# A change to a kernel

A Trainium2 kernel in raw Bass. Each change is traced through the code before it is run; then its result is given, and at the end why.

## The inputs

From the reference program:

~~~python
kernel_name = 'mk_gnn_ffn_d4_gnn_r32_24a8f5'
~~~

The reference program's inputs, by name, type and shape:

~~~text
x: float32 [3125, 256]
src: int32 [50000]
dst: int32 [50000]
edge_attr_64: float32 [50000, 64]
L0_gnn_W_fc: float32 [256, 256]
L0_gnn_W_e: float32 [64, 256]
L0_gnn_attn_h: float32 [8, 32]
L0_gnn_attn_e: float32 [8, 32]
L0_gnn_attn_t: float32 [8, 32]
L0_gnn_bias: float32 [8, 32]
L0_ffn_Wr: float32 [256, 8]
L0_ffn_br: float32 [8]
L0_ffn_W1: float32 [8, 256, 256]
L0_ffn_b1: float32 [8, 256]
L0_ffn_g1: float32 [8, 256]
L0_ffn_be1: float32 [8, 256]
L0_ffn_m1: float32 [8, 256]
L0_ffn_v1: float32 [8, 256]
L0_ffn_W2: float32 [8, 256, 256]
L0_ffn_b2: float32 [8, 256]
L0_ffn_g2: float32 [8, 256]
L0_ffn_be2: float32 [8, 256]
L0_ffn_m2: float32 [8, 256]
L0_ffn_v2: float32 [8, 256]
L0_ffn_Wo: float32 [8, 256, 256]
L0_ffn_bo: float32 [8, 256]
L1_gnn_Wq: float32 [256, 256]
L1_gnn_bq: float32 [256]
L1_gnn_Wk: float32 [256, 256]
L1_gnn_bk: float32 [256]
L1_gnn_Wv: float32 [256, 256]
L1_gnn_bv: float32 [256]
L1_gnn_Ws: float32 [256, 256]
L1_gnn_bs: float32 [256]
L1_gnn_Wl: float32 [3, 256, 256]
L1_gnn_bl: float32 [3, 256]
L1_gnn_Wr: float32 [3, 256, 256]
L1_gnn_gamma: float32 [3, 256]
L1_gnn_beta: float32 [3, 256]
L1_gnn_alpha_res: float32 []
L1_ffn_Wg: float32 [256, 8]
L1_ffn_bg: float32 [8]
L1_ffn_bias: float32 [8]
L1_ffn_W1: float32 [8, 256, 512]
L1_ffn_b1: float32 [8, 512]
L1_ffn_W2: float32 [8, 512, 256]
L1_ffn_b2: float32 [8, 256]
L2_gnn_W: float32 [256, 256]
L2_gnn_att_src: float32 [4, 64]
L2_gnn_att_dst: float32 [4, 64]
L2_gnn_bias: float32 [256]
L2_ffn_router_w: float32 [8, 256]
L2_ffn_w1: float32 [8, 256, 256]
L2_ffn_b1: float32 [8, 256]
L2_ffn_w2: float32 [8, 256, 256]
L2_ffn_b2: float32 [8, 256]
L3_gnn_W_in: float32 [256, 256]
L3_gnn_b_in: float32 [256]
L3_gnn_W_u0: float32 [320, 256]
L3_gnn_b_u0: float32 [256]
L3_gnn_W_u1: float32 [320, 256]
L3_gnn_b_u1: float32 [256]
L3_gnn_W_ro: float32 [256, 256]
L3_gnn_b_ro: float32 [256]
L3_ffn_W_fx: float32 [256, 512]
L3_ffn_b_fx: float32 [512]
L3_ffn_W_x: float32 [256, 512]
L3_ffn_b_x: float32 [512]
L3_ffn_W_slice: float32 [64, 64]
L3_ffn_b_slice: float32 [64]
L3_ffn_W_q: float32 [64, 64]
L3_ffn_W_k: float32 [64, 64]
L3_ffn_W_v: float32 [64, 64]
L3_ffn_W_out: float32 [512, 256]
L3_ffn_b_out: float32 [256]
L3_ffn_temperature: float32 [1, 8, 1, 1]
~~~

## The kernel

This version passes the check below. Parts that the changes do not touch are left out, as marked.

~~~python
from contextlib import ExitStack
import numpy as np
import concourse.bass as bass
from concourse import mybir
ALU = mybir.AluOpType
ACT = mybir.ActivationFunctionType
F32 = mybir.dt.float32
F32R = mybir.dt.float32r
BF16 = mybir.dt.bfloat16
I32 = mybir.dt.int32
U32 = mybir.dt.uint32
AX_X = mybir.AxisListType.X
ds = bass.ds
P = 128
N = 3125
NT = -(-N // P)
NP_ = NT * P
E = 50000
D = 256
KD = D // P
EA = 64
STEPS = 416
# ... lines 23 to 28 left out
ER, EC = 125, E // 125
BIG = 1.0e30
NE = 8
CH = 5
TOK = CH * P
assert STEPS >= ROWS - 1 + NT - 1 and NT % CH == 0
AC = 272
# ... lines 36 to 41 stand in the diff
CN = NT * P
CB = P * CN
LOOPS = STEPS // W
GP = Q * P
# ... lines 46 to 49 left out
class Order:
    def __init__(self, eng, sem, start=0):
        self.eng, self.sem, self.at = eng, sem, start
    def then(self, ins):
        ins.then_inc(self.sem, 1)
        self.at = self.at + 1
        return ins
    def wait(self):
        self.eng.wait_ge(self.sem, self.at)
    def link(self, ins):
        self.then(ins)
        self.wait()
class Phase:
    def __init__(self, nc):
        self.nc, self.ctx, self.sems = nc, ExitStack(), []
    def __enter__(self):
        return self
    def sem(self, name):
        s = self.nc.alloc_semaphore(name + "_" + str(self.nc.next_id()))
        self.sems.append(s)
        return s
    def sb(self, name, shape, dt):
        return self.ctx.enter_context(self.nc.sbuf_tensor(name + "_" + str(self.nc.next_id()), shape, dt))
    def ps(self, name, shape, dt=F32):
        return self.ctx.enter_context(self.nc.psum_tensor(name + "_" + str(self.nc.next_id()), shape, dt))
# ... lines 75 to 83 left out
        sb, ps, sem = ph.sb, ph.ps, ph.sem
# ... lines 85 to 97 left out
        first = sb("first", [P, NT], F32)
# ... lines 99 to 110 left out
        loaded, consts, counted, summed, done, own, stored, gown = (
            sem(x) for x in ("loaded", "consts", "counted", "summed", "done", "own", "stored", "gown"))
# ... lines 113 to 180 left out
            def _(pe):
                pe.wait_ge(counted, 1)
                nc.tensor.matmul(cnt_ps[:], ones[0:ER, :], cnt[:], start=True, stop=True).then_inc(summed, 1)
def slot_tables(nc, g):
    with Phase(nc) as ph:
        sb, ps, sem = ph.sb, ph.ps, ph.sem
# ... lines 187 to 193 left out
        same = sb("same", [SPG, GROUPS, P], BF16)
        cut = sb("cut", [SPG, GROUPS, P], BF16)
# ... lines 196 to 200 left out
        turned = ps("turned", [P, 2, 512])
        loaded, own, tabbed, turn, taken, sent, sames, fr, loc_out, row_in = (sem(x) for x in (
            "loaded", "own", "tabbed", "turn", "taken", "sent", "sames", "fr", "loc_out", "row_in"))
# ... lines 204 to 206 left out
            def _(pool):
                for q in range(GROUPS):
                    nc.gpsimd.indirect_dma_start(
                        out=ids_i[:, q, :, :].rearrange("p c l -> p (c l)"), out_offset=None, in_=g.ins["ids"],
                        in_offset=bass.IndirectOffsetOnAxis(ap=g.row_b[:, q:q + 1], axis=0)).then_inc(loaded, 16)
# ... lines 212 to 287 left out
        sb, sem = ph.sb, ph.sem
        self.nc, self.g = nc, g
        self.src_i, self.dst_i, self.lo_i, self.tile_i = (sb(n, [ER, EC], I32) for n in ("src_i", "dst_i", "lo_i", "tile_i"))
        self.src, self.dst, self.lo, self.tile, self.row, self.first, self.part = (
            sb(n, [ER, EC], F32) for n in ("src", "dst", "lo", "tile", "row", "first", "part"))
        self.ends_i, self.ends = sb("ends_i", [P, 2, ROWS], I32), sb("ends", [P, 2, ROWS], F32)
        self.same = sb("same", [P, ROWS], BF16)
        self.loaded, self.own, self.cleared, self.xin, self.rows_in, self.ends_in, self.flagged, self.same_out = (
            sem(x) for x in ("loaded", "own", "cleared", "xin", "rows_in", "ends_in", "flagged", "same_out"))
# ... lines 297 to 317 left out
        src, dst, lo, tile, row, first, part = self.src, self.dst, self.lo, self.tile, self.row, self.first, self.part
# ... lines 319 to 361 left out
def node_rows(nc, g, srcs, w_drams, cols, bias, sinks, ln=False, xn=None, xt=None, relu_add=None, heads=None, puts=(0, 0), early=(), feed=None,
              pairs=None, route=None):
    S = len(srcs)
# ... lines 365 to 369 left out
    with Phase(nc) as ph:
        sb, ps, sem = ph.sb, ph.ps, ph.sem
# ... lines 372 to 383 left out
        w_in, own, rows_set, var_set, std_set, turned, taken, multiplied, summed, evacuated, stored = (sem(x) for x in (
# ... lines 385 to 389 left out
        weighed = sb("weighed", [P, KD, D], F32) if per_head else None
        loads = 16 * (len(w_drams) + (1 if bias is not None else 0))
        stores = [(res, table) for _, _, res, table in sinks if table is not None]
# ... lines 393 to 400 left out
        with nc.Block() as block:
            if puts[1]:
                @block.gpsimd
                def _(pool):
                    put_counts(nc, g, pool, *puts)
            elif feed is not None and feed.fetches:
                @block.gpsimd
                def _(pool):
                    feed.fetch(pool)
# ... lines 410 to 416 stand in the diff
                    sp.dma_start(w[:, s_, :, c0:c0 + wd.shape[1]], by_partition(wd)).then_inc(w_in, 16)
                for q, att in enumerate(per_head):
                    sp.dma_start(head_rows[q][:], att.partition_broadcast(P)).then_inc(head_in, 16)
                if bias is not None:
# ... lines 421 to 431 stand in the diff
                if stores:
                    sp.wait_ge(stored, 16 * len(stores) * (NT // CH))
                if pairs is not None:
                    pairs.store(sp)
                if loads:
                    sp.wait_ge(w_in, loads)
            @block.vector
            def _(dve):
# ... lines 440 to 450 left out
                def center(i):
# ... lines 452 to 456 left out
                    for j in range(CH):
                        n = i * CH + j
                        v.tensor_scalar(normal(n), srcs[0][:, n, :], mv[:, b, j, 0:1], rstd[:, b, j:j + 1],
                                        ALU.subtract, ALU.mult).then_inc(rows_set, 1)
# ... lines 461 to 596 left out
def loaded(nc, engine, row, at, n, top):
    _, values = nc.values_load_multi_w_load_instructions(
        row[0:1, ds(at, n)], engines=(engine,), min_val=0, max_val=top,
        skip_runtime_bounds_check_because="the step tables are clamped to this range where they are made")
    return values
class Ring:
    def __init__(self, nc, ph, g, name, width):
        self.nc, self.g = nc, g
        self.rows = ph.sb(f"{name}_rows", [P, W, width], F32)
        self.got = [ph.sem(f"{name}_got{b}") for b in range(Q)]
    def program(self, pool, table, used, at, kept=None):
# ... lines 608 to 617 left out
def edge_sum(nc, g, table, acc, extra, heads=0):
    X = extra.shape[2] if extra is not None else 0
    C = D + X
    with Phase(nc) as ph:
        sb, ps, sem = ph.sb, ph.ps, ph.sem
        ring = Ring(nc, ph, g, "edge", D)
# ... lines 624 to 628 left out
        zeroed, sel_set, extra_set, msg_set, summed, added, far_set = (sem(x) for x in (
            "zeroed", "sel_set", "extra_set", "msg_set", "summed", "added", "far_set"))
# ... lines 631 to 646 left out
            def _(sp):
                for n in range(STEPS // Q if table is None else 0):
                    b = n % Q
                    if n >= Q:
                        sp.wait_ge(msg_set, n - Q + 1)
                    sp.dma_start(ring.rows[:, b * Q:(b + 1) * Q, :].rearrange("p j d -> p (j d)"), g.slot_rows[n]
                                 ).then_inc(ring.got[b], 16)
# ... lines 654 to 726 left out
        sb, ps, sem = ph.sb, ph.ps, ph.sem
        ring = Ring(nc, ph, g, "logit", width)
# ... lines 729 to 737 left out
        sel_set, made, read, own, merged, dumped = (sem(x) for x in ("sel_set", "made", "read", "own", "merged", "dumped"))
# ... lines 739 to 741 left out
        dump = sb("dump", [ER, EC], F32) if pairs else None
# ... lines 743 to 748 left out
            def _(pool):
                if pairs:
                    nc.gpsimd.iota(dump[:].rearrange("p (b j) -> p b j", j=BK), [[0, NB], [1, BK]], (NT + 1) * CB, BK,
                                   allow_small_or_imprecise_dtypes=True).then_inc(dumped, 1)
                ring.program(pool, table, read, lambda n: n + DEEP + 1, kept)
# ... lines 754 to 874 left out
        sb, ps, sem = ph.sb, ph.ps, ph.sem
# ... lines 876 to 885 left out
        first = sb("first", [P, STEPS], F32)
        shrink = sb("shrink", [P, STEPS], F32)
        lower = sb("lower", [P, 2, CS], F32)
        cut = sb("cut", [CS, NCH, P], BF16)
        whole = sb("whole", [CS, NCH], F32)
# ... lines 891 to 902 left out
        sel_set, made, read, copied, weighed, summed, added = (sem(x) for x in (
            "sel_set", "made", "read", "copied", "weighed", "summed", "added"))
        turned, chained, own, lowered, raised, shrunk, flipped, far_set = (sem(x) for x in (
            "turned", "chained", "own", "lowered", "raised", "shrunk", "flipped", "far_set"))
# ... lines 907 to 925 left out
            def _(sp):
                sp.dma_start(cut[:], g.cut_slots[0:SLOTS].rearrange("(c r l) -> r c l", r=CS, l=P)).then_inc(cut_in, 16)
                for n in range(NG):
                    b = n % Q
                    if n >= Q:
                        sp.wait_ge(sel_set, n - Q + 1)
                    sp.dma_start(locs[:, b, :], g.loc_slots[n * GP:(n + 1) * GP].partition_broadcast(P)).then_inc(locs_in[b], 16)
# ... lines 933 to 993 left out
                def add(k, tile):
                    dve.wait_ge(shrunk, 2 * (k // CS) + 2)
                    dve.wait_ge(added, k)
                    dve.wait_ge(summed, k + 1)
                    to = acc[:, ds(tile, 1), 0:C].rearrange("p a c -> p (a c)")
                    v.scalar_tensor_tensor(to, to, shrink[:, k:k + 1], ps_s[:, k % 3, 0:C], ALU.mult, ALU.add).then_inc(added, 1)
# ... lines 1000 to 1141 left out
    def __init__(self, nc, ph, g):
        self.nc, self.g = nc, g
        self.rows = ph.sb("late_rows", [P, W, D], F32)
        self.got = [ph.sem(f"late_got{b}") for b in range(Q)]
        self.kept = [ph.sem(f"late_kept{b}") for b in range(Q)]
# ... lines 1147 to 1163 left out
        sb, ps, sem = ph.sb, ph.ps, ph.sem
# ... lines 1165 to 1171 left out
        lane = sb("lane", [P, NT, H], F32)
# ... lines 1173 to 1177 left out
        ready, laned, thirds, sel_set, far_set, from_set, made, chosen, parted, copied, summed, read, spread = (sem(x) for x in (
            "ready", "laned", "thirds", "sel_set", "far_set", "from_set", "made", "chosen", "parted", "copied", "summed", "read", "spread"))
        with nc.Block() as block:
            @block.gpsimd
            def _(pool):
                nc.gpsimd.iota(lane[:], [[1, NT], [0, H]], 0, 0, allow_small_or_imprecise_dtypes=True).then_inc(laned, 1)
                for n in range(gathers):
                    late.gather(pool, n)
# ... lines 1186 to 1273 left out
                def add(n):
                    both = ps_b[:, n % 2, :].rearrange("p (j c) -> p j c", c=P)
                    v.tensor_copy(second[:, n * Q:n * Q + Q, :], both[:, :, H:2 * H])
                    dve.wait_ge(parted, n + 1)
                    if n >= 2:
                        dve.wait_ge(read, n - 1)
                    v.tensor_tensor(total[:, n % 2, :, :], part[:, n % 2, :, :], both[:, :, 0:H], ALU.add).then_inc(summed, 1)
# ... lines 1281 to 1315 left out
def late_sum(nc, g, late, have, acc, extra, heads):
    X = extra.shape[2]
# ... lines 1318 to 1321 left out
    place, at = [], [0, 0]
# ... lines 1323 to 1326 left out
        sb, ps, sem = ph.sb, ph.ps, ph.sem
# ... lines 1328 to 1333 left out
        zeroed, sel_set, extra_set, msg_v, msg_p, summed, added, far_set = (sem(x) for x in (
            "zeroed", "sel_set", "extra_set", "msg_v", "msg_p", "summed", "added", "far_set"))
# ... lines 1336 to 1435 left out
    S = L * P
    B4 = -(-L // 4)
    with Phase(nc) as ph:
        sb, ps, sem = ph.sb, ph.ps, ph.sem
        lp = sb("lp", [P, L, C, H], F32)
        lt = sb("lt", [CH_, S], F32)
        cut = sb("cut", [CH_, S + 1], BF16)
# ... lines 1443 to 1446 left out
        over = sb("over", [1, 2, H, C], F32)
# ... lines 1448 to 1452 left out
        cut_in, own, laid, turned, kept, ended, lined, carried, begun, topped, back, taken = (sem(x) for x in (
            "cut_in", "own", "laid", "turned", "kept", "ended", "lined", "carried", "begun", "topped", "back", "taken"))
# ... lines 1455 to 1457 left out
                def _(pool):
                    put_counts(nc, g, pool, *puts)
            if late is not None:
                @block.gpsimd
                def _(pool):
                    for n in range(*gathers):
                        late.gather(pool, n)
# ... lines 1465 to 1547 left out
        sb, ps, sem = ph.sb, ph.ps, ph.sem
# ... lines 1549 to 1559 left out
        based, used, summed, sel_set, whole, halved, combined, rectified, turned, taken, made, split, spread, final = (sem(x) for x in (
            "based", "used", "summed", "sel_set", "whole", "halved", "combined", "rectified", "turned", "taken", "made", "split", "spread", "final"))
# ... lines 1562 to 1575 left out
            def _(pool):
                nc.gpsimd.iota(behind[:], [[-P, NT]], 0, 0, allow_small_or_imprecise_dtypes=True).then_inc(based, 1)
# ... lines 1578 to 1689 left out
        turn, loaded = ph.sem("turn"), ph.sem("loaded")
        with nc.Block() as block:
            @block.sync
            def _(sp):
                for out, in_ in loads:
                    sp.dma_start(out, in_).then_inc(loaded, 16)
                if loads:
                    sp.wait_ge(loaded, 16 * len(loads))
# ... lines 1698 to 1719 left out
    order = []
# ... lines 1721 to 1726 left out
    at = {k: n for n, k in enumerate(inner)}
# ... lines 1728 to 1731 left out
        sb, ps, sem = ph.sb, ph.ps, ph.sem
        hid = [sb(f"hid{l}", [P, 2, dims[l + 1] // P, TOK], F32) for l in range(L)]
        b_out = sb("b_out", [P, NE, D], F32)
# ... lines 1735 to 1737 left out
        ps_y = ps("ps_y", [P, 4, 512])
        b_in, made, shaped, made_y, added, stored, wc_in, based = (sem(x) for x in (
            "b_in", "made", "shaped", "made_y", "added", "stored", "wc_in", "based"))
        with nc.Block() as block:
            @block.sync
            def _(sp):
                sp.dma_start(b_out[:].rearrange("p e d -> p (e d)"), row_bc(b_last.rearrange("e d -> (e d)"))).then_inc(b_in, 16)
                for e in range(NE):
                    sp.wait_ge(w_in[e], 16 * (L + 1))
            @block.gpsimd
            def _(pool):
                put_counts(nc, g, pool, PUT1, PUT2)
# ... lines 1750 to 1827 left out
            def _(sp):
                for to, of in pairs:
                    sp.dma_start(to, of).then_inc(out, 16)
                sp.wait_ge(out, 16 * len(pairs))
# ... lines 1832 to 1835 left out
        sb = ph.sb
# ... lines 1837 to 1860 left out
        edge_sum(nc, g, None, tail.acc, weights, heads=8)
# ... lines 1862 to 1869 left out
def ffn0(nc, g, tail):
    with Phase(nc) as ph:
        sb = ph.sb
# ... lines 1873 to 1878 left out
        w_in = [ph.sem(f"w_in{e}") for e in range(NE)]
        node_rows(nc, g, [g.x], [(g.ins["L0_ffn_Wr"], 0, 0)], NE, g.ins["L0_ffn_br"], [(0, NE, w, None)], ln=True, xt=xt, puts=(PUT0, PUT1),
                  early=[(ws[l][:, e, :, :], by_partition(mats[l][e]), w_in[e]) for e in range(NE) for l in range(3)], feed=tail)
# ... lines 1882 to 1891 left out
        bulk(nc, steps + [("v", lambda v: v.tensor_copy(g.deg[:], tail.acc[:, :, D + 8]))], loads=[(vec[q][:], (g.ins["L0_ffn_vec1"], g.ins["L0_ffn_vec2"])[q]) for q in range(2)])
        experts(nc, g, xt, [(g.ins["L0_ffn_W1"], ACT.Relu, vec[0][:, 1, :, :], vec[0][:, 0, :, :]),
# ... lines 1894 to 1902 stand in the diff
        self.picked = sb("picked", [P, 2, CH, NE], F32)
        self.m1, self.idx = sb("m1", [P, NT], F32), sb("idx", [P, CH], F32)
        self.region = sb("region", [P, NE], F32)
# ... lines 1906 to 1916 stand in the diff
            sem(x) for x in ("rows_in", "own", "chosen", "counted", "ranked", "placed", "apart", "raised"))
    def load(self, sp):
        for to, of in zip(self.rows, self.bias_rows):
# ... lines 1920 to 1929 left out
    def pick(self, dve, i):
        v, o = self.nc.vector, self.o
        at = slice(i * CH, i * CH + CH)
        w, oh, oh2, eq, rest = self.w[:, at, :], self.oh[:, at, :], self.oh2[:, at, :], self.eq, self.rest
        wide = lambda a: a.unsqueeze(2).broadcast_to([P, CH, NE])
        across = lambda a: a.unsqueeze(1).broadcast_to([P, CH, NE])
        iota = across(self.g.lane[:, 0:NE])
        def largest(of, top, hot):
            o.link(v.tensor_reduce(top, of, AX_X, ALU.max))
            o.link(v.tensor_tensor(eq[:], of, wide(top), ALU.is_lt))
            o.link(v.scalar_tensor_tensor(eq[:], eq[:], 100.0, iota, ALU.mult, ALU.add))
            o.link(v.tensor_reduce(self.idx[:], eq[:], AX_X, ALU.min))
            o.link(v.tensor_tensor(hot, iota, wide(self.idx[:]), ALU.is_equal))
# ... lines 1943 to 1948 stand in the diff
    def count(self, pe, i, ps_n):
# ... lines 1950 to 1955 left out
    def rank(self, dve, i, ps_n):
        v, o = self.nc.vector, self.o
        at = slice(i * CH, i * CH + CH)
        dve.wait_ge(self.counted, i + 1)
        for j in range(CH):
            n = i * CH + j
            o.link(v.tensor_tensor(self.run[:, n + 1, :], self.run[:, n, :], ps_n[:, 128 + j * NE:128 + (j + 1) * NE], ALU.add))
        o.link(v.tensor_tensor(self.place[:], ps_n[:, 0:CH * NE].rearrange("p (t e) -> p t e", e=NE), self.run[:, at, :], ALU.add))
        for c, hot in enumerate((self.oh, self.oh2)):
# ... lines 1965 to 1971 stand in the diff
                for c in range(2):
                    self.nc.gpsimd.indirect_dma_start(
                        out=self.g.moe_x, out_offset=bass.IndirectOffsetOnAxis(ap=self.into[:, c, t:t + 1], axis=0),
                        in_=xn[:, t, :], in_offset=None).then_inc(self.placed, 16)
    def exponent(self, act):
        act.wait_ge(self.apart, 1)
        self.nc.scalar.activation(self.slots.w1[:], self.slots.w1[:], ACT.Exp).then_inc(self.raised, 1)
    def list_tiles(self, dve):
        v, o, w0, w1 = self.nc.vector, self.o, self.slots.w0, self.slots.w1
        v.tensor_sub(w1[:], w1[:], self.m1[:]).then_inc(self.apart, 1)
        o.link(v.tensor_sub(self.many[:], self.run[:, NT, :], self.region[:]))
        o.link(v.tensor_scalar(self.many_i[:], self.many[:], float(P - 1), None, ALU.add))
# ... lines 1984 to 2009 stand in the diff
def routed_experts(nc, g, xn, w_first, func, b1, wl, b_out, w_in, LOADS, route, skip=False):
    F = w_first.shape[2]
    M = F // P
    R = 3
    eid = route.eid
    TOP = (NE * NT + NE - 1) * P
# ... lines 2016 to 2022 stand in the diff
        ps_t = ps("ps_t", [P, R, 512])
        ps_h = ps("ps_h", [P, R, 512])
        ps_y = ps("ps_y", [P, 2, 512])
# ... lines 2026 to 2033 stand in the diff
            @block.sync
            def _(sp):
                def load(j, row):
                    sp.dma_start(xs[:, j, :], g.moe_x[ds(row, P), :]).then_inc(xs_in[j], 16)
                def load_first(j, e):
                    sp.dma_start(wf[:, j, :, :], w_first[ds(e, 1), :, :].rearrange("a (k p) c -> p (a k) c", p=P)).then_inc(wf_in[j], 16)
                es = loaded(nc, mybir.EngineType.SP, eid, 0, R, NE - 1)
# ... lines 2041 to 2043 left out
                sp.wait_ge(route.placed, 16 * 2 * NT)
                for j in range(R):
                    load(j, rows[j])
                with nc.sync.Fori(0, ES // R - 1) as i:
                    es = loaded(nc, mybir.EngineType.SP, eid, i * R + R, R, NE - 1)
# ... lines 2049 to 2054 stand in the diff
            @block.tensor
            def _(pe):
                pe.sem_inc(made, R)
                pe.sem_inc(made_y, R)
                def turn(i, j):
                    i, j = at(i, j)
                    pe.wait_ge(xs_in[j], i * 16 + 16)
                    pe.wait_ge(taken, i * R + j + 1)
# ... lines 2063 to 2065 left out
                def first(i, j):
                    i, j = at(i, j)
                    pe.wait_ge(wf_in[j], i * 16 + 16)
                    pe.wait_ge(taken, i * R + j + 1 + R)
                    pe.wait_ge(shaped, i * R + j + 1)
# ... lines 2071 to 2076 left out
                def last(i, j, e):
                    pe.wait_ge(shaped, i * R + j + 1 + R)
                    pe.wait_ge(added, i * R + j + 1 + (2, 0, 1)[j])
# ... lines 2080 to 2082 left out
                    ins.then_inc(made_y, 1)
# ... lines 2084 to 2091 left out
                pe.wait_ge(w_in, LOADS)
# ... lines 2093 to 2099 left out
            def _(act):
                a = nc.scalar
                act.sem_inc(taken, R)
                act.sem_inc(shaped, R)
                def take(i, j):
# ... lines 2105 to 2107 left out
                    a.activation(xs_t[:, j, :, :].rearrange("p k n -> p (k n)"), ps_t[:, j, 0:D], ACT.Copy).then_inc(taken, 1)
                def shape(i, j, e):
                    i, j = at(i, j)
                    act.wait_ge(made, i * R + j + 1 + R)
                    act.wait_ge(made_y, i * R + j + 1)
                    for m in range(M):
# ... lines 2114 to 2190 stand in the diff
    def __init__(self, nc, ph, g, hv, top):
        self.nc, self.g, self.hv, self.top = nc, g, hv, top
# ... lines 2193 to 2198 stand in the diff
            self.nc.gpsimd.indirect_dma_start(
                out=self.top[:, n, :], out_offset=None, in_=self.g.seg_rows,
                in_offset=bass.IndirectOffsetOnAxis(ap=self.g.seg_end[:, n:n + 1], axis=0)).then_inc(self.found[n // CH], 16)
    def finish(self, dve, i):
        dve.wait_ge(self.found[i], CH * 16)
        at = self.hv[:, i * CH:(i + 1) * CH, :]
        self.nc.vector.tensor_tensor(at, at, self.top[:, i * CH:(i + 1) * CH, :], ALU.add).then_inc(self.finished, 1)
        dve.wait_ge(self.finished, i + 1)
class EdgeRows:
    fetches = False
    def __init__(self, nc, ph, g, bias):
        self.nc, self.g, self.of = nc, g, bias
        self.acc = ph.sb("acc", [P, NT, AC], F32)
        self.bias = ph.sb("bias", [P, D], F32)
# ... lines 2213 to 2218 stand in the diff
        if i == 0:
            self.o = Order(dve, self.own)
# ... lines 2221 to 2223 left out
        at = slice(i * CH, i * CH + CH)
# ... lines 2225 to 2229 left out
        dve.sem_inc(self.finished, 1)
class LoopRows:
    fetches = False
    def __init__(self, nc, ph, g, bias):
        self.nc, self.g, self.of = nc, g, bias
        self.acc = ph.sb("acc", [P, NT, AC], F32)
        self.hw = ph.sb("hw", [P, NT, D], F32)
        self.cols = ph.sb("cols", [P, NT, 8], F32)
        self.bias = ph.sb("bias", [P, D], F32)
# ... lines 2239 to 2244 stand in the diff
            self.o = Order(dve, self.own)
            dve.wait_ge(self.bias_in, 16)
        at = slice(i * CH, i * CH + CH)
# ... lines 2248 to 2255 left out
        dve.sem_inc(self.finished, 1)
def gnn1(nc, g):
    with Phase(nc) as ph:
        sb = ph.sb
        acc = sb("acc", [P, NT, D + 1], F32)
        with Phase(nc) as p2:
            q = p2.sb("q", [P, NT, D], F32)
            with Phase(nc) as p3:
                k, own = p3.sb("k", [P, NT, D], F32), p3.sb("own", [P, NT, D], F32)
                v_ = acc[:, :, 0:D]
                node_rows(nc, g, [g.x], [(g.ins["L1_gnn_Wq"], 0, 0), (g.ins["L1_gnn_Wk"], 0, D), (g.ins["L1_gnn_Wv"], 0, 2 * D), (g.ins["L1_gnn_Ws"], 0, 3 * D)],
                          4 * D, g.ins["L1_gnn_b"], [(0, D, q, None), (D, 2 * D, k, g.tab_kv[:, 0:D]), (2 * D, 3 * D, v_, g.tab_kv[:, D:2 * D]), (3 * D, 4 * D, own, g.tab_own)],
                          ln=True, puts=(PUT2, EC))
# ... lines 2269 to 2303 left out
        mean_layers(nc, g, h, acc[:, :, 0:D], rdeg, wlr, bl)
def ffn1(nc, g, mix):
# ... lines 2306 to 2318 stand in the diff
        hw, cols, acc = tail.hw, tail.cols, tail.acc
        a_s = sb("a_s", [P, NT, 4], F32)
# ... lines 2321 to 2328 left out
        with Phase(nc) as p2:
            logits, shift, loop_e = (p2.sb(n, [P, STEPS, 4], F32) for n in ("logits", "shift", "loop_e"))
# ... lines 2331 to 2343 left out
        end = sb("end", [P, NT, 1], F32)
# ... lines 2345 to 2353 left out
                  ("v", lambda v: v.reciprocal(den, den))])
def ffn2(nc, g, mix, tail):
# ... lines 2356 to 2368 stand in the diff
    with Phase(nc) as ph:
        sb, ps, sem = ph.sb, ph.ps, ph.sem
# ... lines 2371 to 2374 left out
        run = sb("run", [P, Q, KD, GP], F32)
        back = sb("back", [P, W, D], F32)
# ... lines 2377 to 2382 left out
        w_in, zeroed, made, turned, ran, returned, taken = (sem(x) for x in (
            "w_in", "zeroed", "made", "turned", "ran", "returned", "taken"))
        with nc.Block() as block:
# ... lines 2386 to 2397 left out
            def _(sp):
                for h in range(2):
                    sp.dma_start(w[h * EA:(h + 1) * EA, :], w_dram).then_inc(w_in, 16)
# ... lines 2401 to 2503 left out
def ffn3(nc, g):
    H, G, C = 8, 64, 64
    M = H // 2
# ... lines 2507 to 2550 left out
            def _(pool):
                nc.gpsimd.memset(wsl[:], 0.0).then_inc(clear, 1)
                nc.gpsimd.iota(real[:], [[1, 1]], (NT - 1) * P, 1, allow_small_or_imprecise_dtypes=True).then_inc(placed, 1)
# ... lines 2554 to 2571 left out
            def _(act):
                for k in range(KD):
                    act.wait_ge(turned, k + 1)
                    nc.scalar.activation(wx_t[:, k, :, :].rearrange("p m n -> p (m n)"), ps_w[:, k, :], ACT.Copy).then_inc(taken, 1)
# ... lines 2576 to 2646 left out
                def keep(t):
                    act.wait_ge(tmade, t + 1)
                    a.activation(wt[:, :, t * P:(t + 1) * P], ps_t[:].rearrange("p (m n) -> p m n", m=M), ACT.Copy).then_inc(ttaken, 1)
# ... lines 2650 to 2662 left out
                def add(t):
                    dve.wait_ge(lmade, t + 1)
                    if t >= 3:
                        dve.wait_ge(wset, t - 2)
                    v.tensor_tensor(flat(z[:, t % 3, :, :]), ps_l[:, t % 2, :], bz[:], ALU.add).then_inc(added, 1)
# ... lines 2668 to 2733 left out
        def _(pool):
            pool.wait_ge(b_in, 16)
            nc.gpsimd.tensor_tensor(g.x[:], g.x[:], bias[:].unsqueeze(1).broadcast_to([P, NT, D]), ALU.add)
        @block.sync
        def _(sp):
            sp.dma_start(bias[:], row_bc(g.ins["L3_ffn_b_out"])).then_inc(b_in, 16)
            for t, s_ in ((wq[:], g.ins["L3_ffn_W_q"]), (wk[:], g.ins["L3_ffn_W_k"]), (wv[:], g.ins["L3_ffn_W_v"]),
                          (wout[:], g.ins["L3_ffn_W_out"].rearrange("(h c) d -> c h d", c=C))):
                sp.dma_start(t, s_).then_inc(w_in, 16)
            sp.wait_ge(w_in, 64)
# ... lines 2744 to 2780 left out
        def _(act):
            act.wait_ge(own, 12)
            nc.scalar.activation(at[:], at[:], ACT.Exp).then_inc(own, 1)
# ... lines 2784 to 2815 left out
def slices_out(nc, g, ph, wt, mix, M):
# ... lines 2817 to 2819 left out
    with nc.Block() as block:
        @block.sync
        def _(sp):
            for i in range(NT // CH):
                sp.wait_ge(added, i * CH + CH)
                sp.dma_start(tile_rows(g.out[i * TOK:(i + 1) * TOK, :]), g.x[:, i * CH:(i + 1) * CH, :]).then_inc(stored, 16)
            sp.wait_ge(stored, 16 * (NT // CH))
        @block.tensor
        def _(pe):
            for t in range(NT):
                if t >= 8:
                    pe.wait_ge(added, t - 7)
                for m in range(M):
                    ins = nc.tensor.matmul(ps_o[:, t % 8, 0:D], wt[:, m, t * P:(t + 1) * P], mix[:, m, :], start=m == 0, stop=m == M - 1)
                ins.then_inc(made, 1)
        @block.vector
        def _(dve):
            for t in range(NT):
                dve.wait_ge(made, t + 1)
                nc.vector.tensor_tensor(g.x[:, t, :], g.x[:, t, :], ps_o[:, t % 8, 0:D], ALU.add).then_inc(added, 1)
def build(nc, ins, out):
    g = Net()
    g.ins, g.out = ins, out
    def dram(name, shape, dt=F32):
        return nc.dram_tensor(name, shape, dt, kind="Internal").ap()
    with ExitStack() as ctx:
        def sb(name, shape, dt=F32):
            return ctx.enter_context(nc.sbuf_tensor(name, shape, dt))
# ... lines 2848 to 2856 left out
        g.seg_rows = dram("seg_rows", [EP + P, D])
        g.tab_kv = dram("tab_kv", [NP_, 2 * D])
# ... lines 2859 to 2866 stand in the diff
        g.slot1 = sb("slot1", [P, STEPS])
        g.pidx = sb("pidx", [P, 1])
# ... lines 2869 to 2889 left out
        with Phase(nc) as ph:
            tail = EdgeRows(nc, ph, g, g.ins["L0_gnn_bias"])
# ... lines 2892 to 2948 left out
~~~

## The check

Each version is built for the chip and then run in the instruction-level simulator with its race detector on. The run must end, and the outputs must be finite and agree with the reference within bounds. A version can fail by a data race, a semaphore race, a deadlock, NaN or inf, wrong values, a read of memory that it has not written, or a refusal by the build. The simulator fills memory that was never written with NaN and refuses most reads of bytes that still belong to an earlier tile.

## Change 1, to the kernel above

~~~diff
--- before.py
+++ after.py
@@ -36,6 +36,7 @@
 W = 16
 Q = 4
 ES = 57
+BACK = NP_ + ES * P
 BK = 40
 LATE = (60, 69)
 PUT0, PUT1, PUT2 = 24, 54, 360
@@ -410,7 +411,7 @@
             elif route is not None:
                 @block.gpsimd
                 def _(pool):
-                    route.scatter(pool, xn)
+                    route.scatter(pool)
             @block.sync
             def _(sp):
                 for wd, s_, c0 in w_drams:
@@ -421,11 +422,15 @@
                     sp.dma_start(brow[:, 0:cols], bias.partition_broadcast(P)).then_inc(w_in, 16)
                 if feed is not None:
                     feed.load(sp)
+                for i in range(NT // CH if feed is not None and not stores else 0):
+                    feed.load_more(sp, i)
                 if route is not None:
                     route.load(sp)
                 for to, of, landed in early:
                     sp.dma_start(to, of).then_inc(landed, 16)
                 for i in range(NT // CH if stores else 0):
+                    if feed is not None:
+                        feed.load_more(sp, i)
                     sp.wait_ge(evacuated, i * CH + CH)
                     for res, table in stores:
                         sp.dma_start(tile_rows(table[i * TOK:(i + 1) * TOK, :]), res[:, i * CH:(i + 1) * CH, :]).then_inc(stored, 16)
@@ -1894,9 +1899,10 @@
                             (g.ins["L0_ffn_W2"], ACT.Relu, vec[1][:, 1, :, :], vec[1][:, 0, :, :])],
                 g.ins["L0_ffn_Wo"], g.ins["L0_ffn_bo"], w, ws, w_in)
 class Router:
-    def __init__(self, nc, ph, g, slots, w, bias_rows):
+    def __init__(self, nc, ph, g, slots, w, bias_rows, xn):
         sb, sem = ph.sb, ph.sem
-        self.nc, self.g, self.slots, self.w, self.bias_rows = nc, g, slots, w, bias_rows
+        self.nc, self.g, self.slots, self.w, self.bias_rows, self.xn = nc, g, slots, w, bias_rows, xn
+        self.numbered = sem("numbered")
         self.before, self.ones = sb("before", [P, P], F32), sb("ones", [P, P], F32)
         self.oh, self.oh2 = sb("oh", [P, NT, NE], F32), sb("oh2", [P, NT, NE], F32)
         self.eq, self.rest, self.place, self.part = (sb(n, [P, CH, NE], F32) for n in ("eq", "rest", "place", "part"))
@@ -1906,11 +1912,11 @@
         self.run = sb("run", [P, NT + 1, NE], F32)
         self.slot_f = sb("slot_f", [P, 2, NT], F32)
         self.into = sb("into", [P, 2, NT], I32)
-        self.shift, self.all = sb("shift", [P, NE], F32), sb("all", [P, NT, NE], F32)
-        self.moved = sb("moved", [P, 2, NT], F32)
         self.many_i = sb("many_i", [P, NE], I32)
         self.many, self.end = sb("many", [P, NE], F32), sb("end", [P, NE], F32)
-        self.past, self.tile = sb("past", [1, ES + 3, NE], F32), sb("tile", [1, ES + 3], F32)
+        self.past, self.tile = sb("past", [P, ES + 3, NE], F32), sb("tile", [P, ES + 3], F32)
+        self.expert, self.stop, self.over, self.dump = (sb(n, [P, ES + 3], F32) for n in ("expert", "stop", "over", "dump"))
+        self.mask, self.beyond = sb("mask", [P, ES + 3], I32), sb("beyond", [P, 1], F32)
         self.eid, self.row = sb("eid", [1, ES + 3], I32), sb("row", [1, ES + 3], I32)
         self.rows = [sb(f"row{n}", [P, NE], F32) for n in range(len(bias_rows))]
         self.rows_in, self.own, self.chosen, self.counted, self.ranked, self.placed, self.apart, self.raised = (
@@ -1943,6 +1949,7 @@
         for r in self.rows:
             o.link(v.tensor_tensor(w, w, across(r[:]), ALU.add))
         largest(w, self.m1[:, at], oh)
+        o.then(v.tensor_copy(self.xn[:, at, D + 1], self.idx[:]))
         o.link(v.scalar_tensor_tensor(rest[:], oh, -BIG, w, ALU.mult, ALU.add))
         largest(rest[:], self.slots.w1[:, at], oh2)
         v.tensor_tensor(self.picked[:, i % 2, :, :], oh, oh2, ALU.add).then_inc(self.chosen, 1)
@@ -1965,7 +1972,10 @@
             o.link(v.tensor_tensor(self.part[:], self.place[:], hot[:, at, :], ALU.mult))
             o.link(v.tensor_reduce(self.slot_f[:, c, at], self.part[:], AX_X, ALU.add))
         v.tensor_copy(self.into[:, :, at], self.slot_f[:, :, at]).then_inc(self.ranked, 1)
-    def scatter(self, pool, xn):
+    def scatter(self, pool):
+        xn = self.xn
+        self.nc.gpsimd.iota(xn[:].bitcast(I32)[:, :, D], [[P, NT]], 0, 1).then_inc(self.numbered, 1)
+        pool.wait_ge(self.numbered, 1)
         for i in range(NT // CH):
             pool.wait_ge(self.ranked, i + 1)
             for t in range(i * CH, i * CH + CH):
@@ -1984,26 +1994,34 @@
         o.link(v.tensor_scalar(self.many_i[:], self.many_i[:], 7, None, ALU.arith_shift_right))
         o.link(v.tensor_copy(self.many[:], self.many_i[:]))
         o.link(v.tensor_tensor_scan(self.end[:], self.ones[:, 0:NE], self.many[:], 0.0, ALU.mult, ALU.add))
-        o.link(v.tensor_sub(self.shift[:], self.end[:], self.many[:]))
-        o.link(v.scalar_tensor_tensor(self.shift[:], self.shift[:], float(P), self.region[:], ALU.mult, ALU.subtract))
         o.then(v.tensor_scalar(self.many[:], self.many[:], -1.0, float(NT), ALU.mult, ALU.add))
-        o.link(v.tensor_tensor(self.past[:], self.end[0:1, :].unsqueeze(1).broadcast_to([1, ES + 3, NE]),
-                               self.g.lane[0:1, 0:ES + 3].unsqueeze(2).broadcast_to([1, ES + 3, NE]), ALU.is_le))
+        over_tiles = lambda a: a.unsqueeze(1).broadcast_to([P, ES + 3, NE])
+        o.link(v.tensor_tensor(self.past[:], over_tiles(self.end[:]),
+                               self.g.lane[:, 0:ES + 3].unsqueeze(2).broadcast_to([P, ES + 3, NE]), ALU.is_le))
         o.link(v.tensor_reduce(self.tile[:], self.past[:], AX_X, ALU.add))
-        o.link(v.tensor_scalar(self.eid[:], self.tile[:], float(NE - 1), None, ALU.min))
-        o.link(v.tensor_tensor(self.past[:], self.past[:], self.many[0:1, :].unsqueeze(1).broadcast_to([1, ES + 3, NE]), ALU.mult))
+        o.then(v.tensor_scalar(self.expert[:], self.tile[:], float(NE - 1), None, ALU.min))
+        o.link(v.tensor_scalar(self.eid[:], self.tile[0:1, :], float(NE - 1), None, ALU.min))
+        o.link(v.tensor_tensor(self.past[:], self.past[:], over_tiles(self.many[:]), ALU.mult))
         o.link(v.tensor_reduce(self.tile[:], self.past[:], AX_X, ALU.add))
-        o.link(v.tensor_tensor(self.tile[:], self.tile[:], self.g.lane[0:1, 0:ES + 3], ALU.add))
-        o.link(v.tensor_scalar(self.row[:], self.tile[:], float(P), None, ALU.mult))
-        for c, hot in enumerate((self.oh, self.oh2)):
-            o.link(v.tensor_tensor(self.all[:], hot[:], self.shift[:].unsqueeze(1).broadcast_to([P, NT, NE]), ALU.mult))
-            o.link(v.tensor_reduce(self.moved[:, c, :], self.all[:], AX_X, ALU.add))
-        o.link(v.tensor_add(self.slot_f[:], self.slot_f[:], self.moved[:]))
-        o.link(v.tensor_copy(self.slots.slot[:], self.slot_f[:]))
+        o.link(v.tensor_tensor(self.tile[:], self.tile[:], self.g.lane[:, 0:ES + 3], ALU.add))
+        o.link(v.tensor_scalar(self.row[:], self.tile[0:1, :], float(P), None, ALU.mult))
         dve.wait_ge(self.raised, 1)
         o.link(v.tensor_scalar(w0[:], w1[:], 1.0, None, ALU.add))
         o.link(v.reciprocal(w0[:], w0[:]))
         o.link(v.tensor_mul(w1[:], w1[:], w0[:]))
+    def mark_ends(self, dve):
+        v, o = self.nc.vector, self.o
+        over_tiles = lambda a: a.unsqueeze(1).broadcast_to([P, ES + 3, NE])
+        o.then(v.tensor_scalar(self.beyond[:], self.g.pidx[:], float(NP_), None, ALU.add))
+        o.link(v.tensor_tensor(self.past[:], over_tiles(self.g.lane[:, 0:NE]),
+                               self.expert[:].unsqueeze(2).broadcast_to([P, ES + 3, NE]), ALU.is_equal))
+        o.link(v.tensor_tensor(self.past[:], self.past[:], over_tiles(self.run[:, NT, :]), ALU.mult))
+        o.link(v.tensor_reduce(self.stop[:], self.past[:], AX_X, ALU.add))
+        o.link(v.scalar_tensor_tensor(self.stop[:], self.tile[:], -float(P), self.stop[:], ALU.mult, ALU.add))
+        o.link(v.tensor_scalar(self.over[:], self.stop[:], self.g.pidx[:], None, ALU.is_le))
+        o.then(v.tensor_scalar(self.mask[:], self.over[:], -1.0, None, ALU.add))
+        o.link(v.tensor_scalar(self.dump[:], self.g.lane[:, 0:ES + 3], float(P), self.beyond[:], ALU.mult, ALU.add))
+        o.link(v.tensor_tensor(self.dump[:], self.dump[:], self.over[:], ALU.mult))
 def last_layer(wl, b_out, w_last, b_last, landed):
     return ([(wl[:, e, :, :], by_partition(w_last[e]), landed) for e in range(NE)] +
             [(b_out[:, e, :], b_last[e].partition_broadcast(P), landed) for e in range(NE)])
@@ -2016,7 +2034,9 @@
     with Phase(nc) as ph:
         sb, ps, sem = ph.sb, ph.ps, ph.sem
         wf = sb("wf", [P, R, KD, F], F32)
-        xs = sb("xs", [P, R, D], F32)
+        xs = sb("xs", [P, R, D + 2], F32)
+        own_id, other = sb("own_id", [P, 2], I32), sb("other", [P, 2], F32)
+        into = sb("into", [P, 2 * R], I32)
         xs_t = sb("xs_t", [P, R, KD, P], F32)
         hid = sb("hid", [P, R, M, P], F32)
         y = sb("y", [P, R, D], F32)
@@ -2026,8 +2046,8 @@
         xs_in = [sem(f"xs_in{b}") for b in range(R)]
         wf_in = [sem(f"wf_in{b}") for b in range(R)]
         out = [sem(f"out{b}") for b in range(R)]
-        turned, taken, made, shaped, made_y, added, skipped = (sem(x) for x in (
-            "turned", "taken", "made", "shaped", "made_y", "added", "skipped"))
+        turned, taken, made, shaped, made_y, added, skipped, parted, aimed = (sem(x) for x in (
+            "turned", "taken", "made", "shaped", "made_y", "added", "skipped", "parted", "aimed"))
         def at(i, j):
             return (i, j) if j < R else (i + 1, j - R)
         with nc.Block() as block:
@@ -2049,6 +2069,7 @@
                     rows = loaded(nc, mybir.EngineType.SP, route.row, i * R + R, R, TOP)
                     for j in range(R):
                         sp.wait_ge(turned, i * R + j + 1)
+                        sp.wait_ge(aimed, i * R + j + 1)
                         load(j, rows[j])
                         sp.wait_ge(made, i * R + j + 1 + R)
                         load_first(j, es[j])
@@ -2114,77 +2135,101 @@
                         ins = a.activation(hid[:, j, m, :], ps_h[:, j, m * P:(m + 1) * P], func,
                                            bias=b1[:, ds(e, 1), m:m + 1].rearrange("p a c -> p (a c)"))
                     ins.then_inc(shaped, 1)
-                def keep(i, j):
-                    act.wait_ge(added, i * R + j + 1 + R)
-                    act.dma_start(g.moe_y[ds((i * R + j) * P, P), :], y[:, j, :]).then_inc(out[j], 16)
-                def body(i, before, more):
+                def body(i, more):
                     es = loaded(nc, mybir.EngineType.Activation, eid, i * R, R + 1, NE - 1)
                     for j in range(R):
                         if more or j + 2 < R:
                             take(i, j + 2)
                         if more or j + 1 < R:
                             shape(i, j + 1, es[j + 1])
-                        if j:
-                            keep(i, j - 1)
-                        elif before:
-                            keep(i - 1, R - 1)
                 act.wait_ge(w_in, LOADS)
                 take(0, 0)
                 take(0, 1)
                 shape(0, 0, loaded(nc, mybir.EngineType.Activation, eid, 0, 1, NE - 1)[0])
-                body(0, False, True)
-                with nc.scalar.Fori(1, ES // R - 1) as i:
-                    body(i, True, True)
-                body(ES // R - 1, True, False)
-                keep(ES // R - 1, R - 1)
+                with nc.scalar.Fori(0, ES // R - 1) as i:
+                    body(i, True)
+                body(ES // R - 1, False)
+            @block.gpsimd
+            def _(pool):
+                for n in range(ES):
+                    pool.wait_ge(aimed, n + 1)
+                    pool.wait_ge(added, n + 1 + R)
+                    nc.gpsimd.indirect_dma_start(
+                        out=g.back_rows, out_offset=bass.IndirectOffsetOnAxis(ap=into[:, n % (2 * R):n % (2 * R) + 1], axis=0),
+                        in_=y[:, n % R, :], in_offset=None).then_inc(out[n % R], 16)
                 for b in range(R):
-                    act.wait_ge(out[b], 16 * (ES // R))
+                    pool.wait_ge(out[b], 16 * (ES // R))
             @block.vector
             def _(dve):
                 v = nc.vector
+                def aim(n):
+                    at = n % (2 * R)
+                    dve.wait_ge(xs_in[n % R], 16 * (n // R) + 16)
+                    v.tensor_tensor(own_id[:, n % 2:n % 2 + 1], xs[:].bitcast(I32)[:, n % R, D:D + 1], route.mask[:, n:n + 1],
+                                    ALU.bitwise_and).then_inc(parted, 1)
+                    v.tensor_scalar(other[:, n % 2:n % 2 + 1], xs[:, n % R, D + 1:D + 2], route.expert[:, n:n + 1], float(BACK),
+                                    ALU.not_equal, ALU.mult).then_inc(parted, 1)
+                    dve.wait_ge(parted, 2 * n + 2)
+                    if n >= 2 * R:
+                        dve.wait_ge(out[n % R], 16 * (n // R - 1))
+                    v.scalar_tensor_tensor(into[:, at:at + 1], own_id[:, n % 2:n % 2 + 1], other[:, n % 2:n % 2 + 1], route.dump[:, n:n + 1],
+                                           ALU.add, ALU.add).then_inc(aimed, 1)
+                def add(n, e):
+                    dve.wait_ge(made_y, n + 1 + R)
+                    if n >= R:
+                        dve.wait_ge(out[n % R], 16 * (n // R))
+                    v.tensor_tensor(y[:, n % R, :], ps_y[:, n % R % 2, 0:D], b_out[:, ds(e, 1), :].rearrange("p a c -> p (a c)"),
+                                    ALU.add).then_inc(added, 1)
                 dve.sem_inc(added, R)
+                route.mark_ends(dve)
+                aim(0)
+                aim(1)
                 if skip:
-                    v.tensor_add(g.x[:], g.x[:], xn[:]).then_inc(skipped, 1)
+                    v.tensor_add(g.x[:], g.x[:], xn).then_inc(skipped, 1)
                     dve.wait_ge(skipped, 1)
                 dve.wait_ge(w_in, LOADS)
-                with nc.vector.Fori(0, ES // R) as i:
-                    es = loaded(nc, mybir.EngineType.DVE, eid, i * R, R, NE - 1)
-                    for j in range(R):
-                        dve.wait_ge(made_y, i * R + j + 1 + R)
-                        dve.wait_ge(out[j], i * 16)
-                        v.tensor_tensor(y[:, j, :], ps_y[:, j % 2, 0:D], b_out[:, ds(es[j], 1), :].rearrange("p a c -> p (a c)"),
-                                        ALU.add).then_inc(added, 1)
+                for n in range(ES):
+                    if n % R == 0:
+                        es = loaded(nc, mybir.EngineType.DVE, eid, n, R, NE - 1)
+                    if n + 2 < ES:
+                        aim(n + 2)
+                    add(n, es[n % R])
 class Slots:
     def __init__(self, ph):
         self.w0, self.w1 = ph.sb("w0", [P, NT], F32), ph.sb("w1", [P, NT], F32)
-        self.slot = ph.sb("slot", [P, 2, NT], I32)
         self.back = ph.sb("back", [P, CH, 2, D], F32)
 class Chosen:
     fetches = True
     def __init__(self, nc, ph, g, slots):
         self.nc, self.g = nc, g
-        self.w0, self.w1, self.slot, self.back = slots.w0, slots.w1, slots.slot, slots.back
+        self.w0, self.w1, self.back = slots.w0, slots.w1, slots.back
         self.found = [ph.sem(f"found{b}") for b in range(CH)]
-        self.mixed, self.finished = ph.sem("mixed"), ph.sem("finished")
+        self.weighed, self.half, self.mixed, self.finished = (ph.sem(x) for x in ("weighed", "half", "mixed", "finished"))
+    def load_chunk(self, sp, i):
+        for t in range(i * CH, i * CH + CH):
+            if t >= CH:
+                sp.wait_ge(self.mixed, t - CH + 1)
+            for c in range(2):
+                sp.dma_start(self.back[:, t % CH, c, :], self.g.back_rows[c * BACK + t * P:c * BACK + (t + 1) * P, :]).then_inc(self.found[t % CH], 16)
     def load(self, sp):
-        pass
+        self.load_chunk(sp, 0)
+        self.load_chunk(sp, 1)
+    def load_more(self, sp, i):
+        if i + 2 < NT // CH:
+            self.load_chunk(sp, i + 2)
     def fetch(self, pool):
         for t in range(NT):
-            if t >= CH:
-                pool.wait_ge(self.mixed, 2 * (t - CH) + 2)
-            for c in range(2):
-                self.nc.gpsimd.indirect_dma_start(
-                    out=self.back[:, t % CH, c, :], out_offset=None, in_=self.g.moe_y,
-                    in_offset=bass.IndirectOffsetOnAxis(ap=self.slot[:, c, t:t + 1], axis=0)).then_inc(self.found[t % CH], 16)
+            pool.wait_ge(self.found[t % CH], 32 * (t // CH) + 32)
+            first = self.back[:, t % CH, 0, :]
+            self.nc.gpsimd.tensor_scalar(first, first, self.w0[:, t:t + 1], None, ALU.mult).then_inc(self.weighed, 1)
+            pool.wait_ge(self.weighed, t + 1)
+            self.nc.gpsimd.tensor_tensor(self.g.x[:, t, :], self.g.x[:, t, :], first, ALU.add).then_inc(self.half, 1)
     def finish(self, dve, i):
         for t in range(i * CH, i * CH + CH):
-            dve.wait_ge(self.found[t % CH], 32 * (t // CH) + 32)
-            for c, by in enumerate((self.w0, self.w1)):
-                if c:
-                    dve.wait_ge(self.mixed, 2 * t + 1)
-                self.nc.vector.scalar_tensor_tensor(self.g.x[:, t, :], self.back[:, t % CH, c, :], by[:, t:t + 1], self.g.x[:, t, :],
-                                                    ALU.mult, ALU.add).then_inc(self.mixed, 1)
-        dve.wait_ge(self.mixed, 2 * (i * CH + CH))
+            dve.wait_ge(self.half, t + 1)
+            self.nc.vector.scalar_tensor_tensor(self.g.x[:, t, :], self.back[:, t % CH, 1, :], self.w1[:, t:t + 1], self.g.x[:, t, :],
+                                                ALU.mult, ALU.add).then_inc(self.mixed, 1)
+        dve.wait_ge(self.mixed, i * CH + CH)
         dve.sem_inc(self.finished, 1)
 class Highest:
     fetches = True
@@ -2193,6 +2238,8 @@
         self.found = [ph.sem(f"found{q}") for q in range(CH)]
         self.finished = ph.sem("finished")
     def load(self, sp):
+        pass
+    def load_more(self, sp, i):
         pass
     def fetch(self, pool):
         for n in range(NT):
@@ -2213,6 +2260,8 @@
         self.bias_in, self.own, self.finished = ph.sem("bias_in"), ph.sem("own"), ph.sem("finished")
     def load(self, sp):
         sp.dma_start(self.bias[:], row_bc(self.of)).then_inc(self.bias_in, 16)
+    def load_more(self, sp, i):
+        pass
     def finish(self, dve, i):
         v = self.nc.vector
         den = self.acc[:, :, D:D + 8]
@@ -2239,6 +2288,8 @@
         self.bias_in, self.own, self.finished = ph.sem("bias_in"), ph.sem("own"), ph.sem("finished")
     def load(self, sp):
         sp.dma_start(self.bias[:], row_bc(self.of)).then_inc(self.bias_in, 16)
+    def load_more(self, sp, i):
+        pass
     def finish(self, dve, i):
         v = self.nc.vector
         if i == 0:
@@ -2306,13 +2357,13 @@
     with Phase(nc) as ph:
         sb = ph.sb
         b1 = sb("b1", [P, NE, 4], F32)
-        xn = sb("xn", [P, NT, D], F32)
+        xn = sb("xn", [P, NT, D + 2], F32)
         w = sb("w", [P, NT, NE], F32)
         wl, b_out, w_in = sb("wl", [P, NE, 4, D], F32), sb("b_out", [P, NE, D], F32), ph.sem("w_in")
-        route = Router(nc, ph, g, mix, w, (g.ins["L1_ffn_bg"], g.ins["L1_ffn_bias"]))
+        route = Router(nc, ph, g, mix, w, (g.ins["L1_ffn_bg"], g.ins["L1_ffn_bias"]), xn)
         early = last_layer(wl, b_out, g.ins["L1_ffn_W2"], g.ins["L1_ffn_b2"], w_in) + [(b1[:], g.ins["L1_ffn_b1"], w_in)]
-        node_rows(nc, g, [g.x], [(g.ins["L1_ffn_Wg"], 0, 0)], NE, None, [(0, NE, w, None)], ln=True, xn=xn, early=early, route=route)
-        routed_experts(nc, g, xn, g.ins["L1_ffn_W1"], ACT.Relu, b1, wl, b_out, w_in, 16 * len(early), route)
+        node_rows(nc, g, [g.x], [(g.ins["L1_ffn_Wg"], 0, 0)], NE, None, [(0, NE, w, None)], ln=True, xn=xn[:, :, 0:D], early=early, route=route)
+        routed_experts(nc, g, xn[:, :, 0:D], g.ins["L1_ffn_W1"], ACT.Relu, b1, wl, b_out, w_in, 16 * len(early), route)
 def gnn2(nc, g, mix, tail):
     with Phase(nc) as ph:
         sb = ph.sb
@@ -2356,13 +2407,13 @@
     with Phase(nc) as ph:
         sb = ph.sb
         b1 = sb("b1", [P, NE, 2], F32)
-        xn = sb("xn", [P, NT, D], F32)
+        xn = sb("xn", [P, NT, D + 2], F32)
         w = sb("w", [P, NT, NE], F32)
         wl, b_out, w_in = sb("wl", [P, NE, 2, D], F32), sb("b_out", [P, NE, D], F32), ph.sem("w_in")
-        route = Router(nc, ph, g, mix, w, ())
+        route = Router(nc, ph, g, mix, w, (), xn)
         early = last_layer(wl, b_out, g.ins["L2_ffn_w2"], g.ins["L2_ffn_b2"], w_in) + [(b1[:], g.ins["L2_ffn_b1"], w_in)]
-        node_rows(nc, g, [g.x], [(g.ins["L2_ffn_router_w"], 0, 0)], NE, None, [(0, NE, w, None)], ln=True, xn=xn, early=early, route=route, feed=tail)
-        routed_experts(nc, g, xn, g.ins["L2_ffn_w1"], ACT.Gelu, b1, wl, b_out, w_in, 16 * len(early), route, skip=True)
+        node_rows(nc, g, [g.x], [(g.ins["L2_ffn_router_w"], 0, 0)], NE, None, [(0, NE, w, None)], ln=True, xn=xn[:, :, 0:D], early=early, route=route, feed=tail)
+        routed_experts(nc, g, xn[:, :, 0:D], g.ins["L2_ffn_w1"], ACT.Gelu, b1, wl, b_out, w_in, 16 * len(early), route, skip=True)
 def edge_max(nc, g, table, w_dram):
     R = 3
     HG = GP // 2
@@ -2859,8 +2910,8 @@
         g.tab_own = dram("tab_own", [NP_, D])
         g.tab8 = dram("tab8", [NP_, D + 8])
         g.slot_rows = dram("slot_rows", [STEPS // Q, P, Q * D])
-        g.moe_x = g.slot_rows.rearrange("n p (j d) -> (n p j) d", d=D)
-        g.moe_y = dram("moe_y", [ES * P, D])
+        g.moe_x = g.slot_rows.rearrange("n p d -> (n p d)")[0:(NE * NT + NE) * P * (D + 2)].rearrange("(r d) -> r d", d=D + 2)
+        g.back_rows = dram("back_rows", [2 * BACK, D])
         g.ident = sb("ident", [P, P])
         g.identb = sb("identb", [P, P], BF16)
         g.lane = sb("lane", [P, P])
~~~

### Trace

1. Inventory, in diff order.
- `BACK = NP_ + ES * P` = 3200 + 7296 = 10496.
- `route.scatter(pool)` drops xn. The SP part of `node_rows` gains `load_more` calls.
- `Router` gains xn, `numbered`, `expert`, `stop`, `over`, `dump`, `mask` and `beyond`. `past` and `tile` grow to P partitions. `shift`, `all` and `moved` go.
- `pick` writes xn column D+1; `scatter` writes ids in column D.
- `list_tiles` drops the slot table; `mark_ends` is new.
- `routed_experts`: xs rows of D+2, `own_id`, `other`, `into`, semaphores `parted` and `aimed`. The store moves from ScalarE to an indirect scatter on Pool, and the DVE loop is unrolled.
- `Chosen`: plain loads by SP, half of the mixing on Pool, `weighed` and `half`.
- `Highest`, `EdgeRows` and `LoopRows` get an empty `load_more`.
- `moe_x` becomes a 258-wide view; `back_rows` is [20992, 256].

2. Bounds of `moe_x`. Its view needs 208 * 128 * 258 = 6,868,992 elements. `slot_rows` has 104 * 128 * 1024 = 13,631,488. The largest row start is `TOP` = 207 * 128, and 128 more rows end at 208 * 128. The view fits.

3. Who writes a scattered row's two extra columns? Column D is written by `iota(xn[:].bitcast(I32)[:, :, D], [[P, NT]], 0, 1)`, giving t*128 + p, and `pool.wait_ge(self.numbered, 1)` follows it before any DMA. Column D+1 is written by `o.then(v.tensor_copy(self.xn[:, at, D + 1], self.idx[:]))`. The next `o.link` waits for an `own` count that includes this copy. That also protects `idx` before the second `largest` rewrites it. `ranked` is raised later on the same queue, and the scatter waits on it. Columns 0:D come from `center`. The three column sets are disjoint, so iota and DVE do not touch the same bytes.

4. `list_tiles` and `mark_ends`. `expert` is an `o.then`, followed by an `o.link` on `eid` before `tile` is rewritten. `many` is an `o.then` covered by the next link before `past` uses it. `tile` ends as n + sum over past experts of (NT - many), the region tile. `stop` = run end - 128 * tile, and `over` is stop <= p. For an expert with 130 rows: first tile stop = 130, none over; second tile stop = 2, so p >= 2 is over. Past the last used tile, `expert` is 7 and tile >= 200 while run end <= 25600, so stop <= 0 and every row is over. That is the wanted mask. The final link covers `mask` and `beyond` too. `self.o` was made in an earlier block; its semaphore count carries on, and its engine is still the Vector queue.

5. Row targets in `aim`. For a real row: mask = -1, own_id = id, dump = 0, `other` = 0 where column D+1 equals the expert, else 10496. For a row past the end: mask = 0, own_id = 0, dump = 3200 + 128n + p, `other` 0 or 10496 from stale data. The maximum is 10496 + 3200 + 56*128 + 127 = 20991, the last row of `back_rows`. Could two rows aim at one place? A node appears once as first and once as second choice, and the dump is unique by (n, p). No repetition within a DMA, and none across them. All 3200 ids occur in both halves, because ranking covers all 25 tiles: 6400 rows, at most 50 + 7 = 57 tiles = `ES`. So the later plain loads of rows t*P from 0 and from `BACK` read only written rows.

6. Operand rules. The AND has both inputs and the output in int32; the Trainium skill's page on DVE scalar operands says bitwise operations pass raw bits exactly, so an id stored as a tiny bit pattern survives. The final `scalar_tensor_tensor` converts int32 through fp32; 20991 is far below 2^24. `other` takes one pointer and one immediate, both fp32. All inputs start at partition 0.

7. Reuse of `xs`. `load(j, ...)` for tile n+3 waits `turned` >= n+1 and `aimed` >= n+1. `aimed` is raised by an instruction after `dve.wait_ge(parted, 2 * n + 2)`, so both DVE reads of xs[n%3] have ended. n=0: SP reloads slot 0 after aimed = 1. n=53: aimed = 54, loading tile 56. Since the reload waits for the aim, `xs_in` cannot run past an aim's wait.

8. Reuse of `into`, `y` and `own_id`. aim(6) writes into[0], last read by scatter 0; it waits out[0] >= 16*(2-1) = 16. add(3) waits out[0] >= 16 before writing y[0]. Could scatters 0 and 3 share `out[0]` in flight? Scatter 3 waits added >= 7, that is add(3), which has waited for scatter 0. So no. At the end 19 scatters per slot make 304, which the Pool waits for. `own_id[n%2]` is rewritten by aim(n+2) after aim(n) read it. On the same in-order queue, aim(n+1)'s wait on `parted` lies between, and its awaited instructions stand behind that read in the queue. The hazard is write after read, not a read of fresh data.

9. Is there a cycle? Before add(n) DVE needs tile n+2 in xs. SP loads tile n+2 after turned(n-1), aimed(n-1) and made(n-2). PE's transposes and first products of those tiles depend on `taken`, `shaped` and `added` of still lower tiles, and DVE has added up to n-1. n=0 uses the three initial loads. n=54 aims 56, loaded in the last SP trip. ScalarE no longer waits for `added`, and its bodies still cover 0..17 and 18. Pool scatter n needs only aim(n) and add(n). No cycle shows, though PE's left-out loop order is unseen.

10. `Chosen`. SP issues chunk 0, then chunk 1, whose t=5 waits mixed >= 1. Pool waits found[0] >= 32, scales, waits `weighed`, adds into g.x and raises `half`; DVE mixes on `half` >= 1. Weights and bias were queued on SP before `feed.load`, so nothing DVE needs for finish(0) is stuck behind the wait. `load_more(i)` loads chunk i+2 and waits at most mixed >= 5i+10, which needs only chunks up to i+1. The printed `stored` wait is at the end. Slot reuse: mixed(t-5) implies Pool's half(t-5), so both readers of the slot are done. The last chunk is 4, from i=2; t=24 waits mixed >= 20. `found` counts 32 per turn with no overlap.

11. Remaining places. The DVE unroll loads three register values 19 times; the register limit is not on the page. Space grows by about 1.2 KiB in new Router tiles and loses about as much, so no sum is due. Removed `slot` and `moe_y` have no printed reader left. Stale x in rows past an end goes only to dump rows, which nobody loads.

12. Weighing. Nothing followed to a failure. The riskiest new access is the DVE read of id and expert in `xs` against SP's reload, closed by `sp.wait_ge(aimed, i * R + j + 1)`. Next is the scatter's `into` slot, closed by the `out` wait in `aim`. Residual risk lies in unrolled registers and unseen loop order. The forecast is a pass.

Verdict before the run: it passes the check (chance of passing: 80 in 100).

### Result

The version passed the check. It also gave the right result on a Trainium2 chip.

## Why change 1 passed

A near version failed with a data race:

~~~text
RaceCondition: Single-core race (core 0)
WRITE(back_rows) without proper synchronization with prior op WRITE(back_rows) that updates out1_33983 to 64, but this WRITE only waited on out1_33983 >= 48 since its last clear or decrement (25 increments before that are not counted). Both are SDMA packets (numbered per (queue, engine) ring, over the whole run, in the order their producers registered them): prior is packet #1296 on SWDGE queue 0 (qPoolDynamic) engine 1; current is packet #1298 on SWDGE queue 0 (qPoolDynamic) engine 1: same ring (engine 1), but no packet from #1296 up to (not including) #1298 carries DMB or WB, and a bit on th [cut]
[cut]
~~~

From that version to this one:

~~~diff
--- before.py
+++ after.py
@@ -37,4 +37,5 @@
 Q = 4
 ES = 57
+BACK = NP_ + ES * P
 BK = 40
 LATE = (60, 69)
@@ -2012,5 +2013,5 @@
         v, o = self.nc.vector, self.o
         over_tiles = lambda a: a.unsqueeze(1).broadcast_to([P, ES + 3, NE])
-        o.then(v.tensor_scalar(self.beyond[:], self.g.pidx[:], float(2 * NP_), None, ALU.add))
+        o.then(v.tensor_scalar(self.beyond[:], self.g.pidx[:], float(NP_), None, ALU.add))
         o.link(v.tensor_tensor(self.past[:], over_tiles(self.g.lane[:, 0:NE]),
                                self.expert[:].unsqueeze(2).broadcast_to([P, ES + 3, NE]), ALU.is_equal))
@@ -2020,5 +2021,6 @@
         o.link(v.tensor_scalar(self.over[:], self.stop[:], self.g.pidx[:], None, ALU.is_le))
         o.then(v.tensor_scalar(self.mask[:], self.over[:], -1.0, None, ALU.add))
-        o.link(v.tensor_scalar(self.dump[:], self.over[:], self.beyond[:], None, ALU.mult))
+        o.link(v.tensor_scalar(self.dump[:], self.g.lane[:, 0:ES + 3], float(P), self.beyond[:], ALU.mult, ALU.add))
+        o.link(v.tensor_tensor(self.dump[:], self.dump[:], self.over[:], ALU.mult))
 def last_layer(wl, b_out, w_last, b_last, landed):
     return ([(wl[:, e, :, :], by_partition(w_last[e]), landed) for e in range(NE)] +
@@ -2166,5 +2168,5 @@
                     v.tensor_tensor(own_id[:, n % 2:n % 2 + 1], xs[:].bitcast(I32)[:, n % R, D:D + 1], route.mask[:, n:n + 1],
                                     ALU.bitwise_and).then_inc(parted, 1)
-                    v.tensor_scalar(other[:, n % 2:n % 2 + 1], xs[:, n % R, D + 1:D + 2], route.expert[:, n:n + 1], float(NP_),
+                    v.tensor_scalar(other[:, n % 2:n % 2 + 1], xs[:, n % R, D + 1:D + 2], route.expert[:, n:n + 1], float(BACK),
                                     ALU.not_equal, ALU.mult).then_inc(parted, 1)
                     dve.wait_ge(parted, 2 * n + 2)
@@ -2209,5 +2211,5 @@
                 sp.wait_ge(self.mixed, t - CH + 1)
             for c in range(2):
-                sp.dma_start(self.back[:, t % CH, c, :], self.g.back_rows[c * NP_ + t * P:c * NP_ + (t + 1) * P, :]).then_inc(self.found[t % CH], 16)
+                sp.dma_start(self.back[:, t % CH, c, :], self.g.back_rows[c * BACK + t * P:c * BACK + (t + 1) * P, :]).then_inc(self.found[t % CH], 16)
     def load(self, sp):
         self.load_chunk(sp, 0)
@@ -2910,5 +2912,5 @@
         g.slot_rows = dram("slot_rows", [STEPS // Q, P, Q * D])
         g.moe_x = g.slot_rows.rearrange("n p d -> (n p d)")[0:(NE * NT + NE) * P * (D + 2)].rearrange("(r d) -> r d", d=D + 2)
-        g.back_rows = dram("back_rows", [3 * NP_ + P, D])
+        g.back_rows = dram("back_rows", [2 * BACK, D])
         g.ident = sb("ident", [P, P])
         g.identb = sb("identb", [P, P], BF16)
~~~

Scatters of neighbouring tiles can be in flight together. `pool.wait_ge(added, n + 1 + R)` waits for the same slot's earlier scatter only through `add`, whose wait is on `out[n % R]`. The scatter of tile n+1 therefore does not wait for that of tile n. This is safe only if no two tiles whose scatters can be in flight together aim at one row of `back_rows`.

The near version broke that. It set `dump` to `over` times `beyond`, with `beyond` = 6400 + p. Every row past an end, in any tile, went to 6400 + p, or to 9600 + p when `other` added `NP_`. The message names two writes of `back_rows`: the prior raises `out1` to 64 and the current one waited only for 48. The likely pair is tiles 10 and 12: tile 10 is slot 1's fourth scatter, and `add(10)` waited for 48.

This version gives each tile its own dump rows, 3200 + 128n + p, by `float(P), self.beyond[:], ALU.mult, ALU.add`. `BACK` = 10496 makes room for 57 tiles in each half. The largest row is 20991, the last of 20992. Real ids stay in 0..3199 and 10496..13695.

The rule, no two unordered writes of one place, comes from the message. The DMA skill page agrees: one queue or engine does not order two DMAs.

The trace in hindsight. The forecast was right. Step 5 decided it: "the dump is unique by (n, p). No repetition within a DMA, and none across them" is the property the near version lacked. Step 12 ranked the `xs` reload and the `into` slot as riskiest instead, although the near run failed on the dump rows. One detail of step 9 is wrong: a tile's first product waits for the `taken` of that same tile, by `pe.wait_ge(taken, i * R + j + 1 + R)` with `taken` started at `R`, and not only for still lower tiles; the run ended, so its finding of no cycle stands.

Recounted: 10496, 20991, 6868992, 304 and 57 all hold. Step 9 rested on an unseen PE loop order and step 11 on an unstated register limit. The result closes both for this program: it built, ended in the simulator, and gave the right result on the chip. No chip run of the near version is shown.

To carry over. When a scatter sends unwanted rows to dump places, check that the places differ between every two scatters that may be in flight together, not only within one DMA.
